# A change to a kernel

A Trainium2 kernel in raw Bass. Each change is traced through the code before it is run; then its result is given, and at the end why.

## The inputs

From the reference program:

~~~python
kernel_name = 'mk_gps_d2_gnn_r16_2b2e33'
~~~

The reference program's inputs, by name, type and shape:

~~~text
x: float32 [3125, 256]
src: int32 [100000]
dst: int32 [100000]
edge_attr_64: float32 [100000, 64]
L0_gnn_Wq: float32 [256, 256]
L0_gnn_Wk: float32 [256, 256]
L0_gnn_Wv: float32 [256, 256]
L0_gnn_W1: float32 [64, 256]
L0_gnn_b1: float32 [256]
L0_gnn_W2: float32 [256, 8]
L0_gnn_b2: float32 [8]
L0_gnn_Wo: float32 [256, 256]
L0_gnn_bo: float32 [256]
L0_mix_w_qkv: float32 [256, 768]
L0_mix_b_qkv: float32 [768]
L0_mix_kln_g: float32 [32]
L0_mix_kln_b: float32 [32]
L0_mix_vln_g: float32 [32]
L0_mix_vln_b: float32 [32]
L0_mix_w1: float32 [256, 256]
L0_mix_b1: float32 [256]
L0_mix_w2: float32 [256, 256]
L0_mix_b2: float32 [256]
L0_ffn_gate_w: float32 [256, 8]
L0_ffn_gate_b: float32 [8]
L0_ffn_w1: float32 [8, 256, 1024]
L0_ffn_b1: float32 [8, 1024]
L0_ffn_w2: float32 [8, 1024, 256]
L0_ffn_b2: float32 [8, 256]
L1_gnn_W1: float32 [256, 256]
L1_gnn_W2: float32 [256, 256]
L1_gnn_b: float32 [256]
L1_mix_Wqkv: float32 [768, 256]
L1_mix_ln1_g: float32 [256]
L1_mix_ln1_b: float32 [256]
L1_mix_W1: float32 [256, 256]
L1_mix_b1: float32 [256]
L1_mix_W2: float32 [256, 256]
L1_mix_b2: float32 [256]
L1_mix_ln2_g: float32 [256]
L1_mix_ln2_b: float32 [256]
L1_ffn_attention_mask: float32 [8, 1, 1, 256]
L1_ffn_wr: float32 [256, 1]
L1_ffn_br: float32 [1]
L1_ffn_w1: float32 [256, 1024]
L1_ffn_b1: float32 [1024]
L1_ffn_w2: float32 [1024, 256]
L1_ffn_b2: float32 [256]
~~~

## The kernel

This version passes the check below. Parts that the changes do not touch are left out, as marked.

~~~python
from contextlib import ExitStack
import concourse.bass as bass
from concourse import mybir
F32 = mybir.dt.float32
BF16 = mybir.dt.bfloat16
F32R = mybir.dt.float32r
I32 = mybir.dt.int32
U16 = mybir.dt.uint16
ALU = mybir.AluOpType
ACT = mybir.ActivationFunctionType
AX_X = mybir.AxisListType.X
N, E, D, H, FE = 3125, 100000, 256, 8, 64
HD = D // H
P = 128
RT = 125
NT = N // RT
EW = 128
ET = 784
UN = 5
# ... lines 20 to 23 left out
QT = 4
NQ = GT // QT
EP = 112
EK = ET // EP
KC = D // P
RW = D + H
PP, PK = 98, 8
# ... lines 31 to 48 left out
MIX = (("query", 0), ("turn", 1), ("query2", 0), ("hidden", 1), ("attend", 0), ("out", 1), ("norm", 0), ("norm2", 1))
EXPERTS, FF = 8, 1024
CAP = -(-5 * N // (4 * EXPERTS))
CAPR = 500
FC = FF // P
TOPK = N // 2 - 1
# ... lines 55 to 60 stand in the diff
        self.kept = kept
def stage(nc, s):
    ctx = ExitStack()
    def sb(name, shape, dt=F32):
        return ctx.enter_context(nc.sbuf_tensor(f"{s}_{name}", shape, dt))
    def ps(name, cols=512):
        return ctx.enter_context(nc.psum_tensor(f"{s}_{name}", [P, cols], F32))
    used = []
    def sem(name, kept=None):
        if kept is not None:
            return kept.enter_context(nc.semaphore(f"{s}_{name}"))
        used.append(ctx.enter_context(nc.semaphore(f"{s}_{name}")))
        return used[-1]
# ... lines 74 to 85 left out
def prepare(nc, K, I):
    ctx, sb, ps, sem = stage(nc, "prep")
    with ctx:
# ... lines 89 to 106 left out
        base = sb("base", [PP, 2])
# ... lines 108 to 133 left out
        psT = [ps(f"psT{i}") for i in range(2)]
# ... lines 135 to 143 left out
        step = sem("step")
# ... lines 145 to 221 left out
            def also(ins):
                nonlocal n
                n += 1
                ins.then_inc(step, 1)
# ... lines 226 to 377 left out
        self.K = K
        self.eps = sb("ln_eps", [RT, 1])
        self.xn = [sb(f"ln_xn{u}", [RT, D]) for u in range(UN)]
        self.xt = [sb(f"ln_xt{u}", [P, KC, RT]) for u in range(UN)]
        self.stats = sb("ln_stats", [RT, NT, 6])
        self.mv = sb("ln_mv", [RT, NT, 2])
        self.dev = sb("ln_dev", [RT, NT])
        self.rdev = sb("ln_rdev", [RT, NT])
        self.psT = [ps(f"ln_psT{b}") for b in range(2)]
        self.eps_set = sem("ln_eps_set")
        self.step = sem("ln_step")
# ... lines 389 to 448 left out
def node_tables(nc, K, I):
    ctx, sb, ps, sem = stage(nc, "tab")
    with ctx:
# ... lines 452 to 457 left out
        eps = sb("eps", [P, 1])
        zero = sb("zero", [P, D])
        blocks = sb("blocks", [P, P])
        norm = Norm(K, sb, ps, sem)
# ... lines 462 to 481 left out
        psS = ps("psS")
# ... lines 483 to 545 left out
        def _(pool):
# ... lines 547 to 555 left out
            bias = bm[:].rearrange("p t n -> p (t n)")
# ... lines 557 to 594 left out
        def _(dve):
# ... lines 596 to 620 left out
            def rest(g, i, u, again):
# ... lines 622 to 670 left out
        def _(pe):
# ... lines 672 to 676 left out
            def products(g, i, u, again):
                xt = norm.xt[u]
# ... lines 679 to 722 left out
def edge_attention(nc, K, I):
    ctx, sb, ps, sem = stage(nc, "edge")
    with ctx:
# ... lines 726 to 728 left out
        b1 = sb("b1", [P, KC])
        w2s = sb("w2s", [P, KC, SW])
        w2f = sb("w2f", [P, P])
        b2 = sb("b2", [P, 1])
# ... lines 733 to 740 left out
        st = sb("st", [P, EW])
# ... lines 742 to 762 left out
        both = sb("both", [RT, D])
# ... lines 764 to 796 left out
        out_done = sem("out_done")
# ... lines 798 to 816 left out
        def _(sp):
# ... lines 818 to 878 left out
            def turn(it):
                for p in group_parts(it):
# ... lines 881 to 884 left out
                    for q in range(NQ):
                        Q = G * NQ + q
# ... lines 887 to 930 left out
        def _(dve):
# ... lines 932 to 992 left out
            def turn(it):
                for p in group_parts(it):
                    G = 2 * it + p
                    more = there(G + 1, EG)
                    for q in range(NQ):
                        Q = G * NQ + q
# ... lines 999 to 1033 left out
        def _(act):
# ... lines 1035 to 1061 left out
            def store(Q, b):
                at = ranks(mybir.EngineType.Activation, Q, 1, 2)
                act.wait_ge(row_ready, QT * (Q + 1))
                part = K.part_d[bass.ds(Q * QT * P, QT * P), :].rearrange("(t s) f -> s t f", s=P)
# ... lines 1066 to 1087 left out
            def turn(it):
                for p in group_parts(it):
                    G = 2 * it + p
                    more = there(G + 1, EG)
                    for q in range(NQ):
                        Q = G * NQ + q
# ... lines 1094 to 1121 left out
        def _(pe):
# ... lines 1123 to 1199 left out
            def turn(it):
                for p in group_parts(it):
                    G = 2 * it + p
                    more = there(G + 1, EG)
                    for q in range(NQ):
                        Q = G * NQ + q
# ... lines 1206 to 1248 left out
def join_attention(nc, K, I):
    ctx, sb, ps, sem = stage(nc, "join")
    with ctx:
# ... lines 1252 to 1266 left out
        JW = RW + H
        rhs = sb("rhs", [EP, EK, JW])
        high = sb("high", [EP, EK, JW], F32R)
        rest = sb("rest", [EP, EK, JW], F32R)
        drow = sb("drow", [EP, ET])
        mask = sb("mask", [EP, EK, EP, EK], F32R)
# ... lines 1273 to 1278 left out
        base = sb("base", [EP, EK, RW])
        row = sb("row", [RT, NT, RW])
        den = [sb(f"den{b}", [RT, H]) for b in range(2)]
        rden = [sb(f"rden{b}", [RT, H]) for b in range(2)]
        outn = [sb(f"outn{b}", [RT, D]) for b in range(2)]
        outt = [sb(f"outt{b}", [P, KC, RT]) for b in range(2)]
        psS = [ps(f"psS{b}") for b in range(3)]
        psF = ps("psF")
        psT = [ps(f"psT{b}") for b in range(2)]
# ... lines 1288 to 1290 left out
        step = sem("step")
# ... lines 1292 to 1305 left out
        joined = sem("joined")
        scaled = sem("scaled")
        base_ready = sem("base_ready")
# ... lines 1309 to 1314 left out
        out_done = sem("out_done")
# ... lines 1316 to 1508 left out
def route_experts(nc, K, I):
    ctx, sb, ps, sem = stage(nc, "route")
    with ctx:
        gw = sb("gw", [P, KC, EXPERTS])
        gb = sb("gb", [RT, EXPERTS])
        zero = sb("zero", [RT, 4, D])
        xall = sb("xall", [RT, NT, D])
        eps = sb("eps", [RT, 1])
        stats = sb("stats", [RT, NT, 6])
        mv = sb("mv", [RT, NT, 2])
        dev = sb("dev", [RT, NT])
        rdev = sb("rdev", [RT, NT])
        xt = [sb(f"xt{u}", [P, KC, RT]) for u in range(UN)]
# ... lines 1522 to 1535 left out
        base = sb("base", [RT, EXPERTS])
# ... lines 1537 to 1544 left out
        psT = [ps(f"psT{b}") for b in range(2)]
# ... lines 1546 to 1552 left out
        moments = sem("moments")
# ... lines 1554 to 1560 left out
        step = sem("step")
# ... lines 1562 to 1564 left out
        exp_ready = sem("exp_ready")
# ... lines 1566 to 1594 left out
        def _(dve):
            n = 0
            def also(ins):
                nonlocal n
                n += 1
                ins.then_inc(step, 1)
# ... lines 1601 to 1609 left out
            def normalise(g):
                own = slice(g * UN, (g + 1) * UN)
# ... lines 1612 to 1621 left out
            def route(g):
                own = slice(g * UN, (g + 1) * UN)
# ... lines 1624 to 1672 left out
        def _(act):
            act.wait_ge(eps_set, 1)
            def deviations(g):
                own = slice(g * UN, (g + 1) * UN)
# ... lines 1677 to 1723 left out
        self.K, self.I = K, I
# ... lines 1725 to 1741 left out
        self.step = sem("it_step")
# ... lines 1743 to 1748 left out
        K, e3 = self.K, "(p k) -> p k"
# ... lines 1750 to 1754 left out
        K = self.K
        n = 0
        def also(ins):
            nonlocal n
            n += 1
            ins.then_inc(self.step, 1)
# ... lines 1761 to 1773 left out
        also(dve.scalar_tensor_tensor(out=self.pick[:, :, 2 * EW:PW], in0=hi.rearrange(k3, j=EW), scalar=-float(RT),
                                      in1=src.rearrange(k3, j=EW), op0=ALU.mult, op1=ALU.add))
# ... lines 1776 to 1793 left out
        K = self.K
# ... lines 1795 to 1824 left out
        self.b2 = sb(f"{s}_b2", [rt, nb * D])
# ... lines 1826 to 1834 left out
class Degrees:
    CH, CT, HW = 7, 14, 32
    def __init__(self, K, sb, ps, sem):
        self.K = K
        self.lo = [sb(f"deg_lo{b}", [EW, self.CT, RT], BF16) for b in range(2)]
        self.hi = [sb(f"deg_hi{b}", [EW, self.CT, self.HW], BF16) for b in range(2)]
        self.part = sb("deg_part", [P, RT])
# ... lines 1842 to 1867 left out
    def dve_keep(self, dve):
        ident, n = self.K.ident, 0
# ... lines 1870 to 1884 left out
        self.K, self.tiles, self.rt, self.out = K, tiles, rt, out
        self.row = K.xrow[0:rt, 0:tiles, :]
        self.own = sb("end_own", [rt, tiles, D])
# ... lines 1888 to 1897 left out
        K = self.K
# ... lines 1899 to 1927 left out
def networks(nc, K, I, s, units, rt, weights, bias1, bias2, func, src, dst, count=False, final=False, ahead=None):
    ctx, sb, ps, sem = stage(nc, s)
# ... lines 1930 to 1933 left out
    with ctx:
        nw = 1 if shared else 2
        A = ahead if ahead is not None else Ahead(K, s, sb, sem, nw, nb, rt)
        w1, w2, b1r, b2, w_in, b_in = A.w1, A.w2, A.b1r, A.b2, A.w_in, A.b_in
        b1 = sb("b1", [P, nb * FC])
# ... lines 1939 to 1946 left out
        psT = [ps(f"psT{b}") for b in range(KC)]
# ... lines 1948 to 2123 left out
def message_tables(nc, K, I):
    ctx, sb, ps, sem = stage(nc, "mtab")
    with ctx:
# ... lines 2127 to 2131 left out
        eps = sb("eps", [RT, 1])
        stats = sb("stats", [RT, NT, 6])
        mv = sb("mv", [RT, NT, 2])
        dev = sb("dev", [RT, NT])
        rdev = sb("rdev", [RT, NT])
        frow = [sb(f"frow{u}", [RT, D]) for u in range(UN)]
        low = sb("low", [RT, D])
# ... lines 2139 to 2146 left out
        psT = [ps(f"psT{b}") for b in range(2)]
        psK = [ps(f"psK{b}") for b in range(3)]
        psV = [ps(f"psV{b}") for b in range(2)]
        psS = ps("psS")
# ... lines 2151 to 2161 left out
        moments = sem("moments")
# ... lines 2163 to 2173 left out
        low_ready = sem("low_ready")
        exp_ready = sem("exp_ready")
# ... lines 2176 to 2178 left out
        step = sem("step")
# ... lines 2180 to 2228 left out
        def _(dve):
# ... lines 2230 to 2264 left out
            def values(i):
# ... lines 2266 to 2268 left out
                dve.tensor_scalar(low[:], psK[i % 3][0:RT, 0:D], 0.0, None, ALU.min).then_inc(low_ready, 1)
            def keys(i):
                dve.wait_ge(exp_ready, i + 1)
# ... lines 2272 to 2286 left out
            for c in range(KC):
                dve.tensor_tensor(K.mkv[:, c, :], psS[:, c * P:(c + 1) * P], blocks[:], ALU.mult).then_inc(step, 1)
            dve.tensor_copy(ksum[:], psS[:, KC * P:KC * P + KC]).then_inc(step, 1)
            dve.wait_ge(step, 3)
            for c in range(KC):
                dve.tensor_scalar(K.mks[:, c, :], headcol[:, c, :], ksum[:, c:c + 1], None, ALU.mult).then_inc(step, 1)
        @block.scalar
        def _(act):
            act.activation(root[:], K.deg[:], ACT.Sqrt).then_inc(root_ready, 1)
            def scale(i):
                act.wait_ge(row_in[i % UN], 16 * (i // UN + 1))
                act.activation(row[i % UN][:], row[i % UN][:], ACT.Copy, scale=K.prob[:, i:i + 1]).then_inc(scaled, 1)
            def deviation(g):
                own = slice(g * UN, (g + 1) * UN)
                if g == 0:
                    act.wait_ge(eps_set, 1)
                act.wait_ge(moments, (g + 1) * UN)
                act.activation(dev[:, own], mv[:, own, 1], ACT.Sqrt, bias=eps[:]).then_inc(dev_ready, 1)
            def first(i):
# ... lines 2306 to 2310 left out
                act.activation(frow[i % UN][:], K.xrow[:, i, :], ACT.Copy, scale=K.rdeg[:, i:i + 1]).then_inc(frow_ready, 1)
                act.activation(K.fp[:, i, 0, :], K.xrow[:, i, :], ACT.Copy, scale=K.rdeg[:, i:i + 1]).then_inc(first_ready, 1)
            def keep_turned(i):
                act.wait_ge(turned, i + 1)
                act.activation(K.xt[:, :, i * RT:(i + 1) * RT],
                               psT[i % 2][:, 0:KC * RT].rearrange("p (c n) -> p c n", c=KC), ACT.Copy).then_inc(xt_kept, 1)
            def second(i):
                act.wait_ge(less_first, i + 1)
                act.activation(K.fp[:, i, 1, :], frow[i % UN][:], ACT.Copy).then_inc(second_ready, 1)
            def values(i):
# ... lines 2321 to 2323 left out
                act.activation(vv[i % UN][:], psV[i % 2][0:RT, 0:D], ACT.Copy).then_inc(vv_ready, 1)
            def exponential(i):
                act.wait_ge(low_ready, i + 1)
                if i:
                    act.wait_ge(kk_ready, i)
                act.activation(expk[:], low[:], ACT.Exp).then_inc(exp_ready, 1)
# ... lines 2330 to 2338 left out
        def _(pe):
# ... lines 2340 to 2360 left out
            def accumulate(i):
                pe.wait_ge(kk_ready, i + 1)
                pe.wait_ge(vv_ready, i + 1)
                for c in range(KC):
                    kc = kk[i % UN][:, c * P:(c + 1) * P]
                    pe.matmul(psS[:, c * P:(c + 1) * P], kc, vv[i % UN][:, c * P:(c + 1) * P], start=False, stop=False,
                              skip_group_check=True)
                    m = pe.matmul(psS[:, KC * P + c:KC * P + c + 1], kc, K.ones[0:RT, 0:1], start=False,
                                  stop=i == NT - 1 and c == KC - 1, skip_group_check=True)
                m.then_inc(summed, 1)
            for s in range(STEPS + 1):
                for part, lag in ((accumulate, SUM), (turn, NORM), (key_value, KV)):
                    if tile_of(s, lag) is not None:
                        part(s - lag)
def edge_messages(nc, K, I):
    ctx, sb, ps, sem = stage(nc, "msg")
    with ctx:
        lo_t = sb("lo_t", [EW, IB * P], BF16)
        code_t = sb("code_t", [EW, IB * P], BF16)
        lom = [sb(f"lom{j}", [EW, -(-n // 2), RT, 2], BF16) for j, (_, n) in enumerate(BATCHES)]
        com = [sb(f"com{j}", [EW, -(-n // 2), IC, 2], BF16) for j, (_, n) in enumerate(BATCHES)]
# ... lines 2382 to 2391 stand in the diff
        den = sb("den", [RT, H])
        rden = sb("rden", [RT, H])
        t1 = sb("t1", [RT, D])
        t2 = sb("t2", [RT, D])
        t4 = sb("t4", [RT, D])
        x1 = [sb(f"x1{b}", [RT, D]) for b in range(3)]
# ... lines 2398 to 2400 left out
        st = [sb(f"st{b}", [RT, 6]) for b in range(2)]
        mv = [sb(f"mv{b}", [RT, 2]) for b in range(2)]
        dev = [sb(f"dev{b}", [RT, 1]) for b in range(2)]
        rdev = [sb(f"rdev{b}", [RT, 1]) for b in range(2)]
# ... lines 2405 to 2419 left out
        query_done = sem("query_done")
        qexp_ready = sem("qexp_ready")
        attend_done = sem("attend_done")
        dev1_ready = sem("dev1_ready")
        step_a = sem("step_a")
        x1_turned = sem("x1_turned")
        residual = sem("residual")
        x1t_ready = sem("x1t_ready")
        hidden_done = sem("hidden_done")
        mh_ready = sem("mh_ready")
        out_done = sem("out_done")
        dev2_ready = sem("dev2_ready")
# ... lines 2432 to 2439 left out
        def places(gl, b):
            at_turn = gl * NB + b
            for j in range(UN):
                for k, (what, later) in enumerate(MIX):
                    if at_turn == (j * GL * NB + k * GL * NB // len(MIX)) // UN:
                        yield what, j, later
# ... lines 2446 to 2454 left out
                turn(it)
            turn(UN - 1)
        def held(j):
# ... lines 2458 to 2463 stand in the diff
                sp.dma_start(gb[:, k, :], bcast_row(I[name], RT)).then_inc(w_in, 16)
            load_cols(sp, b1[:], I["L1_mix_b1"], w_in)
            sp.dma_start(b2[:], bcast_row(I["L1_mix_b2"], RT)).then_inc(w_in, 16)
# ... lines 2467 to 2475 left out
        def _(pe):
# ... lines 2477 to 2500 left out
            def mix(it, what, j, later):
                T = it * UN + j - later
                if what == "query":
                    wait(pe, step_a, MA * (T - 1) + 5)
                    for co in range(KC):
                        for c in range(KC):
                            m = pe.matmul(ps_m[:, co * RT:(co + 1) * RT], K.wqkv_t[:, c, co * P:(co + 1) * P],
                                          K.xt[:, c, bass.ds(T * RT, RT)], start=c == 0, stop=c == KC - 1)
                    m.then_inc(query_done, 1)
                if what == "attend":
                    pe.wait_ge(step_a, MA * T + 2)
                    for c in range(KC):
                        pe.matmul(ps_m[0:RT, c * P:(c + 1) * P], qe[:, c, :], K.mkv[:, c, :], start=True, stop=True)
                    for c in range(KC):
                        m = pe.matmul(ps_m[0:RT, D:D + H], qe[:, c, :], K.mks[:, c, :], start=c == 0, stop=c == KC - 1)
                    m.then_inc(attend_done, 1)
                if what == "turn":
                    pe.wait_ge(step_a, MA * (T + 1))
                    wait(pe, step_b, MD * (T - 1) + 1)
                    for c in range(KC):
                        m = pe.transpose(ps_n[:, c * RT:(c + 1) * RT], x1[held(j - later)][:, c * P:(c + 1) * P],
                                         K.ident[0:RT, 0:RT])
                    m.then_inc(x1_turned, 1)
                if what == "hidden":
                    pe.wait_ge(x1t_ready, T + 1)
                    for co in range(KC):
                        for c in range(KC):
                            m = pe.matmul(ps_n[:, co * RT:(co + 1) * RT], K.w1_t[:, c, co * P:(co + 1) * P], x1t[:, c, :],
                                          start=c == 0, stop=c == KC - 1)
                    m.then_inc(hidden_done, 1)
                if what == "out":
                    pe.wait_ge(mh_ready, KC * (T + 1))
                    for c in range(KC):
                        m = pe.matmul(ps_n[0:RT, 0:D], mh[:, c, :], K.w2_t[:, c, :], start=c == 0, stop=c == KC - 1)
                    m.then_inc(out_done, 1)
            def turn(it):
                for gl in range(GL):
# ... lines 2538 to 2541 left out
                    for h in range(NT):
                        for k in range(3):
                            m = pe.matmul(ps_o[gl % 3][0:GR, 0:D], at[gl % 3][:, h, :], K.fp[:, h, k, :],
                                          start=h == 0 and k == 0, stop=h == NT - 1 and k == 2)
                        if h % 3 == 0 and h // 3 < NB:
# ... lines 2547 to 2561 stand in the diff
            def add_bias(it, what, j, later):
                T = it * UN + j - later
                if what == "hidden":
                    pool.wait_ge(x1_turned, T + 1)
                    pool.tensor_tensor(x1[held(j - later)][:], x1[held(j - later)][:], b2[:], ALU.add).then_inc(residual, 1)
            def turn(it):
# ... lines 2568 to 2579 stand in the diff
                act.wait_ge(code_turned, r + 1)
                for k, out in enumerate((code_t, lo_t)):
                    act.activation(turned_to(out, r), turned_from(k, r), ACT.Copy).then_inc(codes_act, 1)
            act.wait_ge(w_in, W_IN)
            def keep(g, gl, b):
# ... lines 2585 to 2588 left out
                act.activation(at[gl % 3][:, :, IR * i0:IR * (i0 + n)].rearrange("p h (i r) -> p h i r", r=IR),
                               ps_a[(NB * gl + b) % 3][0:RT, 0:n * IC].rearrange("p (i h r) -> p h i r", i=n, r=IR),
                               ACT.Copy).then_inc(at_ready, 1)
            def mix(it, what, j, later):
                T = it * UN + j - later
                if what == "query":
                    act.wait_ge(step_a, MA * T + 1)
                    act.activation(qexp[:], qlow[:], ACT.Exp).then_inc(qexp_ready, 1)
                if what == "attend":
                    act.wait_ge(step_a, MA * T + 8)
                    act.activation(dev[0][:], mv[0][:, 1:2], ACT.Sqrt, bias=eps[:, 0:1]).then_inc(dev1_ready, 1)
                if what == "turn":
                    act.wait_ge(x1_turned, T + 1)
                    act.activation(x1t[:], ps_n[:, 0:KC * RT].rearrange("p (c n) -> p c n", c=KC), ACT.Copy).then_inc(x1t_ready, 1)
                if what == "hidden":
                    act.wait_ge(hidden_done, T + 1)
                    for c in range(KC):
                        act.activation(mh[:, c, :], ps_n[:, c * RT:(c + 1) * RT], ACT.Gelu, bias=b1[:, c:c + 1]).then_inc(mh_ready, 1)
                if what == "out":
                    act.wait_ge(step_b, MD * T + 3)
                    act.activation(dev[1][:], mv[1][:, 1:2], ACT.Sqrt, bias=eps[:, 1:2]).then_inc(dev2_ready, 1)
            def turn(it):
                for gl in range(GL):
                    g = it * GL + gl
                    more = there(g + 1, UN * GL)
                    for b in range(NB):
# ... lines 2615 to 2621 stand in the diff
                    act.activation(rows[gl % 3][:], ps_o[gl % 3][0:GR, 0:D], ACT.Copy).then_inc(row_ready, 1)
# ... lines 2623 to 2631 stand in the diff
            dve.tensor_copy(twice[:], K.colb[:, 0:RT].unsqueeze(2).to_broadcast([EW, RT, 2])).then_inc(twice_ready, 1)
            dve.wait_ge(twice_ready, 1)
            for r in range(0, TB, 2):
# ... lines 2635 to 2639 left out
            def marks(g, j):
# ... lines 2641 to 2643 left out
                for out, width, digit in ((lom[j], RT, lo_t), (com[j], IC, code_t)):
                    dve.tensor_tensor(out[:], twice[:, 0:width, :].unsqueeze(1).to_broadcast([EW, n2, width, 2]),
                                      digit[:, bass.ds(g * GI + i0, 2 * n2)].rearrange("e (k j) -> e k j", j=2).unsqueeze(2)
# ... lines 2647 to 2650 left out
            def mix(it, what, j, later):
                T = it * UN + j - later
                xi = K.xrow[:, bass.ds(T, 1), :].rearrange("p o d -> p (o d)")
                def then_a(n, ins):
                    ins.then_inc(step_a, 1)
                    dve.wait_ge(step_a, MA * T + n)
                def then_b(n, ins):
                    ins.then_inc(step_b, 1)
                    dve.wait_ge(step_b, MD * T + n)
                if what == "query":
                    dve.wait_ge(query_done, T + 1)
# ... lines 2662 to 2667 left out
                if what == "attend":
                    dve.wait_ge(attend_done, T + 1)
# ... lines 2670 to 2678 left out
                if what == "norm":
                    dve.wait_ge(dev1_ready, T + 1)
# ... lines 2681 to 2685 left out
                if what == "out":
                    dve.wait_ge(residual, T + 1)
                    dve.wait_ge(out_done, T + 1)
# ... lines 2689 to 2692 left out
                if what == "norm2":
                    dve.wait_ge(dev2_ready, T + 1)
                    then_b(4, dve.reciprocal(rdev[1][:], dev[1][:]))
                    then_b(5, dve.scalar_tensor_tensor(out=t4[:], in0=t3[:], scalar=mv[1][:, 0:1], in1=gb[:, 2, :],
                                                       op0=ALU.subtract, op1=ALU.mult))
                    then_b(6, dve.scalar_tensor_tensor(out=t4[:], in0=t4[:], scalar=rdev[1][:], in1=gb[:, 3, :],
# ... lines 2699 to 2701 left out
            def turn(it):
                for gl in range(GL):
                    g = it * GL + gl
                    for b in range(NB):
                        if b % 2 == 0:
                            n = len(BATCHES) + b // 2 + AHEAD
# ... lines 2708 to 2719 stand in the diff
        w1 = sb("w1", [P, KC, D])
        w2 = sb("w2", [P, KC, D])
        b = sb("b", [RT, D])
        drow = sb("drow", [EP, ET])
        space = K.fp[:].rearrange("p i t d -> p (i t d)").bitcast(F32)
        mask = sb("mask", [EP, EK, EP, EK], F32R)
        high = sb("high", [EP, EK, D], F32R)
        rest = sb("rest", [EP, EK, D], F32R)
        edge0 = space[0:EP, 4 * UN * D:4 * UN * D + EK * D].rearrange("e (k d) -> e k d", k=EK)
        base = space[0:EP, 4 * UN * D + EK * D:4 * UN * D + 2 * EK * D].rearrange("e (k d) -> e k d", k=EK)
        row = space[0:RT, 0:2 * UN * D].rearrange("p (u d) -> p u d", d=D)
# ... lines 2731 to 2734 left out
        emb2 = [space[0:RT, (2 + v) * UN * D:(3 + v) * UN * D].rearrange("p (u d) -> p u d", d=D) for v in range(2)]
        sqr = [sb(f"sqr{v}", [RT, D]) for v in range(2)]
        nn = sb("nn", [RT, NT])
        nrm = sb("nrm", [RT, NT])
        nrc = sb("nrc", [RT, NT])
        rn = sb("rn", [RT, NT])
# ... lines 2741 to 2746 stand in the diff
        masked = sem("masked")
        high_ready = sem("high_ready")
        rest_ready = sem("rest_ready")
        edge_in = sem("edge_in", kept=K.kept)
        base_in = sem("base_in", kept=K.kept)
        joined = sem("joined")
        base_ready = sem("base_ready")
# ... lines 2754 to 2760 left out
        emb_done = sem("emb_done")
        emb_ready = sem("emb_ready")
        squared = sem("squared")
# ... lines 2764 to 2770 stand in the diff
            load_chunks(sp, w1[:], I["L1_gnn_W1"], w_in)
            load_chunks(sp, w2[:], I["L1_gnn_W2"], w_in)
            sp.dma_start(b[:], bcast_row(I["L1_gnn_b"], RT)).then_inc(w_in, 16)
        @block.gpsimd
        def _(pool):
# ... lines 2776 to 2778 left out
            pool.memset(base, 0.0).then_inc(cleared, 1)
            pool.wait_ge(cleared, 1)
            pool.nop(nofuse=True)
            for k in range(EK):
                pool.indirect_dma_start(base[:, k, :].bitcast(I32), None, K.part1_d,
                                        bass.IndirectOffsetOnAxis(ap=K.bidx[:, k, 1:2], axis=0),
                                        bounds_check=UN * GL * GR - 1, oob_is_err=False).then_inc(base_in, 16)
            for k in range(EK):
                pool.wait_ge(base_ready, k + 1)
                pool.nop(nofuse=True)
                pool.indirect_dma_start(K.part1_d, bass.IndirectOffsetOnAxis(ap=K.bidx[:, k, 1:2], axis=0),
                                        base[:, k, :].bitcast(I32), None,
# ... lines 2791 to 2793 left out
            for i in range(NT):
                if i >= 2 * UN and i % UN == 0:
                    pool.wait_ge(ab_ready, 2 * (i - UN))
                    pool.nop(nofuse=True)
                pool.indirect_dma_start(row[:, i % (2 * UN), :].bitcast(I32), None, K.part1_d,
# ... lines 2799 to 2815 stand in the diff
            def operands(i):
                v = i % 2
                if i % UN == 0:
# ... lines 2819 to 2821 left out
                for k, op in enumerate((ALU.add, ALU.mult)):
                    dve.scalar_tensor_tensor(out=ab[v][k][:], in0=row[:, i % (2 * UN), :], scalar=hrd[:, i:i + 1], in1=K.xrow[:, i, :],
                                             op0=ALU.mult, op1=op).then_inc(ab_ready, 1)
            def embed(i):
                v = i % 2
                dve.wait_ge(emb_done, i + 1)
                dve.tensor_tensor(emb[v][:], psE[v][0:RT, 0:D], b[:], ALU.add).then_inc(emb_ready, 1)
# ... lines 2829 to 2833 left out
            def lengths(g):
# ... lines 2835 to 2838 left out
                dve.reciprocal(rn[:, c], nrc[:, c]).then_inc(rn_step, 1)
# ... lines 2840 to 2843 left out
            for i in range(NT + 2 + UN + 1):
# ... lines 2845 to 2850 left out
                if 0 <= r and r % UN == 0:
                    lengths(r // UN)
                if 0 <= r < NT:
# ... lines 2854 to 2864 stand in the diff
                    act.wait_ge(squared, i - 1)
                act.activation(sqr[i % 2][:], emb2[i // UN % 2][:, i % UN, :], ACT.Square, accum_out=nn[:, i:i + 1]).then_inc(squared, 1)
                if i % UN == UN - 1:
                    g = i // UN
                    act.wait_ge(squared, i + 1)
                    act.activation(nrm[:, g * UN:(g + 1) * UN], nn[:, g * UN:(g + 1) * UN], ACT.Sqrt).then_inc(nrm_ready, 1)
            for i in range(NT):
# ... lines 2872 to 2875 left out
                act.activation(abt[v][:], psT[v][:, 0:2 * KC * RT].rearrange("p (c n) -> p c n", c=2 * KC), ACT.Copy).then_inc(abt_ready, 1)
                if i >= 2:
                    square(i - 2)
            square(NT - 2)
# ... lines 2880 to 2895 stand in the diff
                if i >= 2:
                    pe.wait_ge(abt_ready, i - 1)
                for k in range(2):
                    for c in range(KC):
                        t = pe.transpose(psT[v][:, (KC * k + c) * RT:(KC * k + c + 1) * RT], ab[v][k][:, c * P:(c + 1) * P],
                                         K.ident[0:RT, 0:RT])
                t.then_inc(turned, 1)
            def products(i):
# ... lines 2904 to 2907 left out
                for k, w in enumerate((w1, w2)):
                    for c in range(KC):
                        m = pe.matmul(psE[v][0:RT, 0:D], abt[v][:, KC * k + c, :], w[:, c, :], start=k == 0 and c == 0,
# ... lines 2911 to 2918 left out
def route_topk(nc, K, I, A, weights, bias1, bias2):
    ctx, sb, ps, sem = stage(nc, "topk")
    with ctx:
# ... lines 2922 to 2925 left out
        eps = sb("eps", [RT, 1])
        stats = sb("stats", [RT, NT, 6])
        mv = sb("mv", [RT, NT, 2])
        dev = sb("dev", [RT, NT])
        rdev = sb("rdev", [RT, NT])
# ... lines 2931 to 2937 left out
        low = sb("low", [RT, NT])
        base = [sb(f"base{w}", [RT, 1]) for w in range(2)]
# ... lines 2940 to 2959 left out
        own = sb("own", [TKR, TU * UT])
        gone = sb("gone", [TKR, TU * UT])
        before = [sb(f"before{b}", [TKR, UT, RT]) for b in range(2)]
# ... lines 2963 to 2975 left out
        step = sem("step")
# ... lines 2977 to 3002 left out
        def _(pool):
            pool.memset(onesb[:], 1.0).then_inc(consts, 1)
            pool.iota(slot_i[:], [[1, US]], base=0, channel_multiplier=0).then_inc(consts, 1)
# ... lines 3006 to 3042 left out
            def also(ins):
                nonlocal n
                n += 1
                ins.then_inc(step, 1)
# ... lines 3047 to 3118 left out
        def _(act):
            act.wait_ge(measured, 2 * NT + 1)
            act.activation(dev[:], mv[:, :, 1], ACT.Sqrt, bias=eps[:]).then_inc(dev_ready, 1)
# ... lines 3122 to 3148 left out
def program(nc, I, out):
    ctx = ExitStack()
    with ctx:
        def sb(name, shape, dt=F32):
            return ctx.enter_context(nc.sbuf_tensor(f"all_{name}", shape, dt))
        def dram(name, shape, dt=F32):
            return nc.dram_tensor(f"scratch_{name}", shape, dt).ap()
        K = Kept(ctx)
        K.x = sb("x", [RT, NT, D])
        K.ident = sb("ident", [P, P])
        K.tri = sb("tri", [P, P])
        K.ones = sb("ones", [P, P])
        K.col = sb("col", [P, P])
        K.colb = sb("colb", [P, P], BF16)
        K.row_i = sb("row_i", [P, 1], I32)
        K.rowf = sb("rowf", [P, 1])
        K.rowb = sb("rowb", [P, 1], BF16)
        K.identb = sb("identb", [P, P], BF16)
        K.deg = sb("deg", [RT, NT])
        K.mfirst = sb("mfirst", [P, EG])
        K.mlast = sb("mlast", [P, EG])
        K.part_d = dram("part", [ET * P, RW], I32)
        K.has = sb("has", [RT, NT])
        K.rdeg = sb("rdeg", [RT, NT])
        K.join = sb("join", [EP, EK, 2 * H + 1])
        K.tilebase = sb("tilebase", [P, NT])
        K.prob = sb("prob", [RT, NT])
        K.slot = sb("slot", [RT, NT], I32)
        K.ebuf_d = dram("ebuf", [EXPERTS * CAPR, D])
        K.ey_d = dram("ey", [EXPERTS * CAPR, D])
        K.part1_d = dram("part1", [UN * GL * GR, D], I32)
        K.pick_d = dram("pick", [ET, PW], BF16)
        K.v_d = dram("v", [ET])
        K.ends_d = dram("ends", [ET])
        K.row0_d = dram("row0", [ET])
        K.startp = sb("startp", [RT, NT, 2], I32)
        K.far = sb("far", [1, 2], I32)
        K.bidx = sb("bidx", [EP, EK, 2], I32)
        K.start_d = dram("start", [N + 1, 2], I32)
        K.xn_d = dram("xn", [N, D + 1])
        K.mks = sb("mks", [P, KC, H])
        K.weight = sb("weight", [RT, NT])
        K.mfirst_d = dram("mfirst", [P, EG])
        K.mlast_d = dram("mlast", [P, EG])
        K.src_hi, K.src_lo = (sb(n, [EW, ET], BF16) for n in ("shi", "slo"))
        K.dfirst = sb("dfirst", [EP, EK])
        K.xt = sb("xt", [P, KC, N])
        K.mkv = sb("mkv", [P, KC, P])
        K.kv_d = dram("kv", [N + 1, 2 * D])
        K.qc_d = dram("qc", [QR, 3 * D], BF16)
        K.tile_d = dram("tile", [ET, TW])
        K.seg_d = dram("seg", [ET * EW], BF16)
        K.neg_d = dram("neg", [ET, EW + 1])
        K.cont_d = dram("cont", [ET])
        K.dfirst_d = dram("dfirst", [ET])
        K.code_d = dram("code", [ET])
        K.single_d = dram("single", [ET])
        with ExitStack() as first_layer:
            def sb0(name, shape, dt=F32):
                return first_layer.enter_context(nc.sbuf_tensor(f"first_{name}", shape, dt))
# ... lines 3209 to 3216 left out
        K.pk = sb("pk", [P, IB, PW], BF16)
        K.row0 = sb("row0", [EP, EK])
        K.e0 = sb("e0", [EP, EK], I32)
        layer0_experts(nc, K, I)
        K.wqkv_t = sb("wqkv_t", [P, KC, 3 * D])
        K.w1_t = sb("w1_t", [P, KC, D])
        K.w2_t = sb("w2_t", [P, KC, D])
# ... lines 3224 to 3231 stand in the diff
        K.at = sb("at", [TKR, TU * UT], I32)
        K.to = sb("to", [TKR, TU * UT], I32)
        weights = I["L1_ffn_w1"], I["L1_ffn_w2"]
        bias1, bias2 = I["L1_ffn_b1"].rearrange("(c p) -> c p", p=P), I["L1_ffn_b2"].rearrange("(o d) -> o d", o=1)
        A = Ahead(K, "net1", sb, lambda n: ctx.enter_context(nc.semaphore(f"net1_{n}")), 1, 1, TKR)
        route_topk(nc, K, I, A, weights, bias1, bias2)
        networks(nc, K, I, "ffn1", TU, TKR, weights, bias1, bias2, ACT.Gelu_apprx_tanh, None, out, final=True, ahead=A)
_OUT = ((N, D), "float32")
# ... lines 3240 to 3245 left out
def kernel(**inputs):
# ... lines 3247 to 3263 left out
    shape, dtype = _OUT
# ... lines 3265 to 3268 left out
~~~

## The check

Each version is built for the chip and then run in the instruction-level simulator with its race detector on. The run must end, and the outputs must be finite and agree with the reference within bounds. A version can fail by a data race, a semaphore race, a deadlock, NaN or inf, wrong values, a read of memory that it has not written, or a refusal by the build. The simulator fills memory that was never written with NaN and refuses most reads of bytes that still belong to an earlier tile. The race detector takes semaphore waits and drains, with what follows from them, as order. Queue order serves between TensorE's matmuls and transposes, except in the row-tile case below; on another engine it does not order a compute instruction's write after an earlier compute instruction's read, whatever the distance. It also counts as data races, when nothing orders them, two engines on one PSUM bank and 32-partition quadrant, reads included; two matmuls from different row tiles of one tiling mode into one bank and quadrant; and two Pool instructions in which different Q7 cores both read or both write the same 16 partitions, the cores being counted from each operand's start partition. A wait on an engine's compute instruction covers its earlier compute instructions. Most reads of SBUF or PSUM bytes last written under another tensor's name are refused, padding included.

## Change 1, to the kernel above

~~~diff
--- before.py
+++ after.py
@@ -55,6 +55,7 @@
 UT = 4
 TU = 4
 TKR = -(-TOPK // (UT * TU))
+ML = 5
 assert 3 * UN * GL * GI >= N + ET + 2 * ET and N % RT == 0 and ET * EW >= E and ET % GT == 0 and EG == 2 * NT - 1 and GT * H == P
 class Kept:
     def __init__(self, kept):
@@ -2382,10 +2383,7 @@
         twice = sb("twice", [EW, RT, 2], BF16)
         at = [sb(f"at{a}", [RT, NT, GR], BF16) for a in range(3)]
         rows = [sb(f"rows{a}", [GR, D]) for a in range(3)]
-        gb = sb("gb", [RT, 4, D])
-        b1 = sb("b1", [P, KC])
-        b2 = sb("b2", [RT, D])
-        eps = sb("eps", [RT, 2])
+        gb, b1, b2, eps = K.mix_gb, K.mix_b1, K.mix_b2, K.mix_eps
         qlow = sb("qlow", [P, KC, RT])
         qexp = sb("qexp", [P, KC, RT])
         qe = sb("qe", [P, KC, RT])
@@ -2458,6 +2456,8 @@
             return 2 if j % UN == UN - 1 else j % UN % 2
         def first_tile(it, j, later):
             return isinstance(it, int) and it == 0 and j < later
+        def kept_back(it, j, later):
+            return isinstance(it, int) and it * UN + j - later >= NT - ML
         @block.sync
         def _(sp):
             for k, name in enumerate(("L1_mix_ln1_g", "L1_mix_ln1_b", "L1_mix_ln2_g", "L1_mix_ln2_b")):
@@ -2547,15 +2547,12 @@
                             if more:
                                 count(g + 1, (gl + 1) % GL, h // 3)
                             for what, j, later in places(gl, h // 3):
-                                if not first_tile(it, j, later):
+                                if not first_tile(it, j, later) and not kept_back(it, j, later):
                                     mix(it, what, j, later)
                     m.then_inc(rows_done, 1)
             for b in range(NB):
                 count(0, 0, b)
             loops(pe, turn)
-            for what, later in MIX:
-                if later:
-                    mix(UN, what, 0, later)
         @block.gpsimd
         def _(pool):
             pool.wait_ge(w_in, W_IN)
@@ -2568,12 +2565,9 @@
                 for gl in range(GL):
                     for b in range(NB):
                         for what, j, later in places(gl, b):
-                            if not first_tile(it, j, later):
+                            if not first_tile(it, j, later) and not kept_back(it, j, later):
                                 add_bias(it, what, j, later)
             loops(pool, turn)
-            for what, later in MIX:
-                if later:
-                    add_bias(UN, what, 0, later)
         @block.scalar
         def _(act):
             for r in range(1, TB, 2):
@@ -2615,7 +2609,7 @@
                         if more:
                             keep(g + 1, (gl + 1) % GL, b)
                         for what, j, later in places(gl, b):
-                            if not first_tile(it, j, later):
+                            if not first_tile(it, j, later) and not kept_back(it, j, later):
                                 mix(it, what, j, later)
                     act.wait_ge(rows_done, g + 1)
                     wait(act, rows_out[gl % 3], 16 * (it * (GL // 3) + gl // 3))
@@ -2623,9 +2617,6 @@
             for b in range(NB):
                 keep(0, 0, b)
             loops(act, turn)
-            for what, later in MIX:
-                if later:
-                    mix(UN, what, 0, later)
         @block.vector
         def _(dve):
             dve.memset(eps[:], EPS).then_inc(w_in, 1)
@@ -2708,12 +2699,9 @@
                             if there(g + n // len(BATCHES), UN * GL):
                                 marks(g + n // len(BATCHES), n % len(BATCHES))
                         for what, j, later in places(gl, b):
-                            if not first_tile(it, j, later):
+                            if not first_tile(it, j, later) and not kept_back(it, j, later):
                                 mix(it, what, j, later)
             loops(dve, turn)
-            for what, later in MIX:
-                if later:
-                    mix(UN, what, 0, later)
 def join_messages(nc, K, I):
     ctx, sb, ps, sem = stage(nc, "mjoin")
     with ctx:
@@ -2741,6 +2729,17 @@
         psS = [ps(f"psS{v}") for v in range(4)]
         psT = [ps(f"psT{v}") for v in range(2)]
         psE = [ps(f"psE{v}") for v in range(2)]
+        part = [(psT + psE)[j // 2][:, j % 2 * D:(j % 2 + 1) * D] for j in range(ML)]
+        own = K.pk[:].rearrange("p c w -> p (c w)").bitcast(F32)[:, 0:2 * ML * D].rearrange("p (n d) -> p n d", d=D)
+        low = [own[:, j, 0:KC * RT].rearrange("p (c n) -> p c n", c=KC) for j in range(ML)]
+        qe = [own[:, ML + j, 0:KC * RT].rearrange("p (c n) -> p c n", c=KC) for j in range(ML)]
+        x1 = space[0:RT, 2 * UN * D:(2 * UN + ML) * D].rearrange("p (u d) -> p u d", d=D)
+        den = sb("den", [RT, ML, H])
+        rden = sb("rden", [RT, ML, H])
+        st = sb("st", [RT, 2, ML, 6])
+        mv = sb("mv", [RT, 2, ML, 2])
+        dev = sb("dev", [RT, 2, ML])
+        rdev = sb("rdev", [RT, 2, ML])
         w_in = sem("w_in")
         drow_in = sem("drow_in")
         cleared = sem("cleared")
@@ -2764,7 +2763,25 @@
         nrm_ready = sem("nrm_ready")
         rn_step = sem("rn_step")
         x_ready = sem("x_ready")
+        query_done = sem("query_done")
+        low_ready = sem("low_ready")
+        exp_ready = sem("exp_ready")
+        qe_ready = sem("qe_ready")
+        attend_done = sem("attend_done")
+        step = sem("step")
+        moments1 = sem("moments1")
+        dev1_ready = sem("dev1_ready")
+        x1_ready = sem("x1_ready")
+        x1_turned = sem("x1_turned")
+        x1t_ready = sem("x1t_ready")
+        hidden_done = sem("hidden_done")
+        mh_ready = sem("mh_ready")
+        out_done = sem("out_done")
+        moments2 = sem("moments2")
+        dev2_ready = sem("dev2_ready")
         block = ctx.enter_context(nc.Block())
+        def pair(j):
+            return min(j // 2 * 2 + 2, ML)
         @block.sync
         def _(sp):
             sp.dma_start(drow[:], bcast_row(K.dfirst_d, EP)).then_inc(drow_in, 16)
@@ -2799,17 +2816,83 @@
                                         bass.IndirectOffsetOnAxis(ap=K.startp[:, i, 1:2], axis=0)).then_inc(row_in[i // UN], 16)
         @block.vector
         def _(dve):
+            n = 0
+            def also(ins):
+                nonlocal n
+                n += 1
+                ins.then_inc(step, 1)
+            def settle():
+                dve.wait_ge(step, n)
+            def turned_part(j):
+                return part[j][:, 0:KC * RT].rearrange("p (c n) -> p c n", c=KC)
             dve.tensor_tensor(hrd[:], K.has[:], K.rdeg[:], ALU.mult).then_inc(hrd_ready, 1)
+            for j in range(ML):
+                dve.wait_ge(query_done, pair(j))
+                dve.tensor_scalar(low[j], turned_part(j), 0.0, None, ALU.min).then_inc(low_ready, 1)
+            for j in range(ML):
+                dve.wait_ge(exp_ready, j + 1)
+                dve.scalar_tensor_tensor(out=qe[j], in0=turned_part(j), scalar=0.0, in1=low[j],
+                                         op0=ALU.max, op1=ALU.add).then_inc(qe_ready, 1)
             dve.wait_ge(drow_in, 16)
             same_owner(dve, K, drow, mask, masked)
             dve.wait_ge(edge_in, 16 * EK)
             for k in range(EK):
                 dve.wait_ge(high_ready, k + 1)
                 dve.tensor_tensor(rest[:, k, :], edge0[:, k, :], high[:, k, :].bitcast(F32), ALU.subtract).then_inc(rest_ready, 1)
+            def add_base(ks):
+                for k in ks:
+                    dve.wait_ge(joined, k + 1)
+                    dve.tensor_tensor(base[:, k, :], base[:, k, :], psS[k % 4][0:EP, 0:D], ALU.add).then_inc(base_ready, 1)
+            def moments(r, sem):
+                for j in range(ML):
+                    also(dve.bn_stats(st[:, r, j, :], x1[:, j, :]))
+                settle()
+                for j in range(ML):
+                    dve.bn_aggr(mv[:, r, j, :], st[:, r, j, :]).then_inc(sem, 1)
+            def norm(r):
+                also(dve.reciprocal(rdev[:, r, :], dev[:, r, :]))
+                for j in range(ML):
+                    also(dve.scalar_tensor_tensor(out=x1[:, j, :], in0=x1[:, j, :], scalar=mv[:, r, j, 0:1],
+                                                  in1=K.mix_gb[:, 2 * r, :], op0=ALU.subtract, op1=ALU.mult))
+                settle()
+            dve.wait_ge(attend_done, ML)
+            also(dve.tensor_scalar(den[:].rearrange("p j h -> p (j h)"), psE[1][0:RT, 0:ML * H], 1e-6, None, ALU.add))
+            settle()
+            also(dve.reciprocal(rden[:], den[:]))
+            settle()
+            for j in range(ML):
+                also(dve.tensor_tensor(x1[:, j, :].rearrange("p (h d) -> p h d", h=H),
+                                       part[j][0:RT, :].rearrange("p (h d) -> p h d", h=H),
+                                       rden[:, j, :].unsqueeze(2).to_broadcast([RT, H, HD]), ALU.mult))
+            settle()
+            also(dve.tensor_tensor(x1[:], x1[:], K.xrow[:, NT - ML:NT, :], ALU.add))
+            settle()
+            moments(0, moments1)
             dve.wait_ge(base_in, 16 * EK)
-            for k in range(EK):
-                dve.wait_ge(joined, k + 1)
-                dve.tensor_tensor(base[:, k, :], base[:, k, :], psS[k % 4][0:EP, 0:D], ALU.add).then_inc(base_ready, 1)
+            add_base((0, 1))
+            dve.wait_ge(dev1_ready, 1)
+            norm(0)
+            for j in range(ML):
+                dve.scalar_tensor_tensor(out=x1[:, j, :], in0=x1[:, j, :], scalar=rdev[:, 0, j:j + 1], in1=K.mix_gb[:, 1, :],
+                                         op0=ALU.mult, op1=ALU.add).then_inc(x1_ready, 1)
+            add_base((2, 3, 4))
+            dve.wait_ge(x1_turned, ML)
+            also(dve.tensor_tensor(x1[:], x1[:], K.mix_b2[:].unsqueeze(1).to_broadcast([RT, ML, D]), ALU.add))
+            add_base((5, 6))
+            settle()
+            for j in range(ML):
+                dve.wait_ge(out_done, pair(j))
+                also(dve.tensor_tensor(x1[:, j, :], x1[:, j, :], part[j][0:RT, :], ALU.add))
+            settle()
+            moments(1, moments2)
+            dve.wait_ge(dev2_ready, 1)
+            norm(1)
+            for j in range(ML):
+                also(dve.scalar_tensor_tensor(out=x1[:, j, :], in0=x1[:, j, :], scalar=rdev[:, 1, j:j + 1], in1=K.mix_gb[:, 3, :],
+                                              op0=ALU.mult, op1=ALU.add))
+            settle()
+            also(dve.tensor_tensor(K.x[:, NT - ML:NT, :], K.x[:, NT - ML:NT, :], x1[:], ALU.add))
+            settle()
             dve.wait_ge(hrd_ready, 1)
             dve.wait_ge(own_ready, NT)
             dve.wait_ge(w_in, 48)
@@ -2854,11 +2937,30 @@
                     residual(r)
         @block.scalar
         def _(act):
+            for j in range(ML):
+                act.wait_ge(low_ready, j + 1)
+                act.activation(low[j], low[j], ACT.Exp).then_inc(exp_ready, 1)
             act.wait_ge(edge_in, 16 * EK)
             for k in range(EK):
                 act.activation(high[:, k, :], edge0[:, k, :], ACT.Copy).then_inc(high_ready, 1)
-            for i in range(NT):
+            def mask_own(i):
                 act.activation(K.xrow[:, i, :], K.xrow[:, i, :], ACT.Copy, scale=K.has[:, i:i + 1]).then_inc(own_ready, 1)
+            for i in range(10):
+                mask_own(i)
+            act.wait_ge(moments1, ML)
+            act.activation(dev[:, 0, :], mv[:, 0, :, 1], ACT.Sqrt, bias=K.mix_eps[:, 0:1]).then_inc(dev1_ready, 1)
+            for j in range(ML):
+                act.wait_ge(x1_turned, pair(j))
+                act.activation(low[j], part[j][:, 0:KC * RT].rearrange("p (c n) -> p c n", c=KC), ACT.Copy).then_inc(x1t_ready, 1)
+            for j in range(ML):
+                act.wait_ge(hidden_done, pair(j))
+                for c in range(KC):
+                    act.activation(qe[j][:, c, :], part[j][:, c * RT:(c + 1) * RT], ACT.Gelu, bias=K.mix_b1[:, c:c + 1]
+                                   ).then_inc(mh_ready, 1)
+            for i in range(10, NT):
+                mask_own(i)
+            act.wait_ge(moments2, ML)
+            act.activation(dev[:, 1, :], mv[:, 1, :, 1], ACT.Sqrt, bias=K.mix_eps[:, 1:2]).then_inc(dev2_ready, 1)
             def square(i):
                 act.wait_ge(emb_ready, 2 * i + 2)
                 if i >= 2:
@@ -2880,16 +2982,50 @@
             square(NT - 1)
         @block.tensor
         def _(pe):
+            def join(ms):
+                for m in ms:
+                    if m >= 4:
+                        pe.wait_ge(base_ready, m - 3)
+                    for k in range(EK):
+                        pe.matmul(psS[m % 4][0:EP, 0:D], mask[:, k, :, m], high[:, k, :], start=k == 0, stop=False)
+                        t = pe.matmul(psS[m % 4][0:EP, 0:D], mask[:, k, :, m], rest[:, k, :], start=False, stop=k == EK - 1)
+                    t.then_inc(joined, 1)
+            for j in range(ML):
+                for co in range(KC):
+                    for c in range(KC):
+                        t = pe.matmul(part[j][:, co * RT:(co + 1) * RT], K.wqkv_t[:, c, co * P:(co + 1) * P],
+                                      K.xt[:, c, (NT - ML + j) * RT:(NT - ML + j + 1) * RT], start=c == 0, stop=c == KC - 1)
+                t.then_inc(query_done, 1)
+            for j in range(ML):
+                pe.wait_ge(qe_ready, pair(j))
+                for c in range(KC):
+                    pe.matmul(part[j][0:RT, c * P:(c + 1) * P], qe[j][:, c, :], K.mkv[:, c, :], start=True, stop=True)
+                for c in range(KC):
+                    t = pe.matmul(psE[1][0:RT, j * H:(j + 1) * H], qe[j][:, c, :], K.mks[:, c, :], start=c == 0, stop=c == KC - 1)
+                t.then_inc(attend_done, 1)
             pe.wait_ge(masked, EK)
             pe.wait_ge(high_ready, EK)
             pe.wait_ge(rest_ready, EK)
-            for m in range(EK):
-                if m >= 4:
-                    pe.wait_ge(base_ready, m - 3)
-                for k in range(EK):
-                    pe.matmul(psS[m % 4][0:EP, 0:D], mask[:, k, :, m], high[:, k, :], start=k == 0, stop=False)
-                    t = pe.matmul(psS[m % 4][0:EP, 0:D], mask[:, k, :, m], rest[:, k, :], start=False, stop=k == EK - 1)
-                t.then_inc(joined, 1)
+            join((0, 1, 2, 3))
+            for j in range(ML):
+                pe.wait_ge(x1_ready, pair(j))
+                for c in range(KC):
+                    t = pe.transpose(part[j][:, c * RT:(c + 1) * RT], x1[:, j, c * P:(c + 1) * P], K.ident[0:RT, 0:RT])
+                t.then_inc(x1_turned, 1)
+            join((4,))
+            for j in range(ML):
+                pe.wait_ge(x1t_ready, pair(j))
+                for co in range(KC):
+                    for c in range(KC):
+                        t = pe.matmul(part[j][:, co * RT:(co + 1) * RT], K.w1_t[:, c, co * P:(co + 1) * P], low[j][:, c, :],
+                                      start=c == 0, stop=c == KC - 1)
+                t.then_inc(hidden_done, 1)
+            join((5, 6))
+            for j in range(ML):
+                pe.wait_ge(mh_ready, KC * pair(j))
+                for c in range(KC):
+                    t = pe.matmul(part[j][0:RT, :], qe[j][:, c, :], K.w2_t[:, c, :], start=c == 0, stop=c == KC - 1)
+                t.then_inc(out_done, 1)
             def turn(i):
                 v = i % 2
                 pe.wait_ge(ab_ready, 2 * i + 2)
@@ -3224,8 +3360,15 @@
         K.xrow = sb("xrow", [RT, NT, D])
         K.fp = sb("fp", [RT, NT, 3, D], BF16)
         message_tables(nc, K, I)
-        edge_messages(nc, K, I)
-        join_messages(nc, K, I)
+        with ExitStack() as mixing:
+            def sb1(name, shape, dt=F32):
+                return mixing.enter_context(nc.sbuf_tensor(f"mix_{name}", shape, dt))
+            K.mix_gb = sb1("gb", [RT, 4, D])
+            K.mix_b1 = sb1("b1", [P, KC])
+            K.mix_b2 = sb1("b2", [RT, D])
+            K.mix_eps = sb1("eps", [RT, 2])
+            edge_messages(nc, K, I)
+            join_messages(nc, K, I)
         K.xw = K.fp[:].rearrange("p i t d -> p i (t d)").bitcast(F32)[:, :, 0:D]
         K.chosen = K.xt[0:TKR].rearrange("p c n -> p (c n)")[:, 0:TU * UT * (D + 1)].rearrange("p (t d) -> p t d", d=D + 1)
         K.chosen_in = [ctx.enter_context(nc.semaphore(f"chosen_in{u}")) for u in range(TU)]
~~~

### Trace

1. The hunks in diff order.
- `ML = 5` is added.
- The edge stage takes `gb, b1, b2, eps` from `K.mix_*` instead of its own tensors.
- `kept_back` is added, and the PE, Pool, ACT and DVE turns skip those tiles. The four tails `mix(UN, ...)` / `add_bias(UN, ...)` go.
- The join stage gains `part` (halves of psT0, psT1, psE0), `own`/`low`/`qe` over `K.pk`, `x1` over `K.fp`, six small tensors, 16 semaphores and `pair`.
- DVE, ACT and PE of the join stage gain the mix of tiles 20..24, woven between `add_base`, `mask_own` and `join`.
- `program` wraps both stages in `mixing` with four tensors.

2. Is each tile mixed exactly once? NT = 25, so `it * UN + j - later >= 20` skips only at the integer `it` = 4. There T = 20 + j - later, and only j = 0, later = 1 survives (T = 19: turn, hidden, out, norm2). Its later = 0 parts ran at it = 3, j = 4. Register-valued turns reach T = 19 at most. The removed tails were T = 24, and the join stage covers 20..24. `add_bias` for T = 19 runs at it = 4, so `residual` reaches 20 for DVE's wait. Waits such as `MA * (T - 1) + 5` look back only, so no surviving wait needs a skipped increment.

3. Do the views fit? `own` needs 2·5·256 = 2560 fp32. `lo_t` holds IB·128 codes for UN·GL·GI items. The assert `3 * UN * GL * GI >= 5477` gives at least 1826 items, so IB ≥ 15. PW = 3·EW = 384, from the `2 * EW:PW` slice paired with `j=EW`. 15·384 bf16 = 2880 fp32, which is enough. In `space` (25·768/2 = 9600 fp32) `row` is 0..2560, `x1` 2560..3840, `emb2[0]` 2560..3840, `edge0` 5120..6912 and `base` 6912..8704. Only `emb2[0]` overlaps `x1`, and it is needed after the embeds begin. The last use of `x1` is the K.x add, followed by `settle()`, before any `operands` or `embed`.

4. SBUF total in the join stage, in bytes. The persistent tensors: x 25600, xrow 25600, fp 38400, xt 25000, pk 11520 (IB = 15), wqkv/w1/w2 10240, the hi/lo pair 3136, four P×P fp32 2048, mkv 1024, the others about 2500; together 145070. The join stage: w1, w2, b 5120, drow 3136, mask 21952, high and rest 14336, sqr 2048, norms 400; with hrd, ab, abt and emb of the left-out lines inferred from use, about 10244. That gives 57236. New: 4096 + 8 + 1024 + 8, then 160 + 160 + 240 + 80 + 40 + 40, about 5856. The sum is 208162, plus perhaps 1.2 KB of rounding, against about 208 KiB usable ("SBUF — State Buffer" in the Trainium skill). It fits by about 3.5 KB, resting on the inferred ab/abt/emb. PSUM stays at 8 banks.

5. Query phase. PE writes part0 and part1 (psT0), part2 and part3 (psT1), part4 (psE0), each with `query_done`. Could DVE read a bank that PE still writes? DVE waits `pair(j)` = 2, 2, 4, 4, 5, so both halves of a bank are complete. Within a bank each group finishes before the next `start`. By the Trainium skill's PSUM page this clears bits and not data, so finished halves survive. ACT's in-place Exp waits `low_ready` j + 1; DVE's `qe[j]` waits `exp_ready` j + 1.

6. Attend phase. PE waits `qe_ready` 2, 2, 4, 4, 5 before rewriting part[j], so DVE's reads of that bank, the earlier `low` reads included, are over. The denominators go to psE[1] columns 8j..8j+7, a bank that nothing else touches yet. DVE reads only after `attend_done` 5. The den, reciprocal, product and residual steps are each separated by `settle()`, whose `n` equals the `step` increments issued so far.

7. `K.xrow`: ACT scales it in place while DVE adds tiles 20..24 unscaled. Before `moments1` ACT touches tiles 0..9 only. Tiles 10..24 follow its wait for `moments1` = 5, which comes after DVE's add and its settle. Ordered, and the unscaled value is the one used.

8. Norm 0. `mv` is written by `bn_aggr` without a step increment; is DVE's read ordered? DVE waits `dev1_ready`, which ACT raises after `moments1` = 5, so the order follows. `rdev` and the first `x1` product are settled before use. The second product raises `x1_ready` to 5.

9. Transpose and hidden. PE waits `x1_ready` pair(j) and overwrites part[j], whose DVE readers settled earlier. ACT copies to `low[j]` after `x1_turned` pair(j); the old readers of `low` (DVE for `qe`) precede through `moments1`. PE's hidden matmuls wait `x1t_ready` pair(j), so ACT has left that bank. Gelu waits `hidden_done` pair(j) and overwrites `qe[j]`, whose PE readers precede through `attend_done`. The out matmuls wait `mh_ready` 4, 4, 8, 8, 10. DVE's sum waits `out_done` 2, 2, 4, 4, 5. No bank has two engines at once.

10. DVE's in-place `x1 + b2` follows `x1_turned` = 5. PE reads `x1` before that, and DVE's own `x1_ready` writes are covered through PE. It is settled before the out sum.

11. Deadlock. PE: join 0..3, transposes, join 4 (`base_ready` ≥ 1), hidden, joins 5 and 6 (≥ 2, ≥ 3), out. DVE: `add_base` 0, 1 needs `joined` 2; norm 0; `add_base` 2..4 needs `joined` 5, which PE reaches once all `x1_ready` are up; then 5 and 6 need `joined` 7. PE's hidden needs only ACT's copies, and ACT at that point needs `moments1` and `x1_turned`. `base_ready` 3 precedes DVE's `x1_turned` wait. ACT's masks 10..24 come after Gelu, and DVE waits `own_ready` only after the mix. No cycle.

12. psS reuse: m = 4, 5, 6 overwrite banks 0, 1, 2 after `base_ready` 1, 2, 3, as DVE's reads require. Later PE writes to psT and psE follow `ab_ready`, raised by DVE after its last mix read.

13. Arithmetic against the edge version: step counts 5, 8 and 11 for `step_a` match product, aggregate and norm. `mix_gb` rows 0, 1, 2, 3 are used in order, b2 is added after the transpose, and `norm2` uses `gb` 2 and 3. The final lines 2699-2701 and the 1e-6 line are left out; an add into `K.x` is consistent with what remains.

14. Operand rules: every Vector instruction takes at most one PSUM input, all operands start at partition 0, PSUM writes come from PE as fp32, and Pool touches none of it. The mix parameters are written in the edge stage under the names read here and live until `mixing` closes after the join.

15. Weighing: no fault was found. The riskiest new access is the sharing of psT/psE bank halves between PE, ACT and DVE, closed by `pair(j)` in every wait. What remains open is the SBUF margin and the unseen final lines. The forecast is a pass.

Verdict before the run: it passes the check (chance of passing: 84 in 100).

### Result

The version passed the check.

## Why change 1 passed

A near version failed with a data race:

~~~text
PsumBankConflict: PSUM bank conflict (core 0): DVE READ(mjoin_psT0) and the earlier PE WRITE(mjoin_psT0) both use PSUM bank 4, partitions 0-31, and nothing orders them: the earlier instruction is PE instruction #13173 and engine DVE is only synchronized with PE instructions through #13169.
Prior Instruction I-21598 :  PE Matmult out=[dt.float32@mjoin_psT0_set+381:[[512, 128], [1, 125]]] in=[dt.float32@all_xt_set+5750:[[6250, 128], [1, 125]], dt.float32@all_wqkv_t_set+896:[[1536, 128], [1, 128]]] start_tensor_calc=False stop_tensor_calc=True tile_size=(128, 128) tile_position=(0, 0)  update:S[mjoin_query_done]++1
[cut]
~~~

From that version to this one (the hunks that bear on the fault; one other is left out):

~~~diff
--- before.py
+++ after.py
@@ -2781,4 +2781,6 @@
         dev2_ready = sem("dev2_ready")
         block = ctx.enter_context(nc.Block())
+        def pair(j):
+            return min(j // 2 * 2 + 2, ML)
         @block.sync
         def _(sp):
@@ -2826,5 +2828,5 @@
             dve.tensor_tensor(hrd[:], K.has[:], K.rdeg[:], ALU.mult).then_inc(hrd_ready, 1)
             for j in range(ML):
-                dve.wait_ge(query_done, j + 1)
+                dve.wait_ge(query_done, pair(j))
                 dve.tensor_scalar(low[j], turned_part(j), 0.0, None, ALU.min).then_inc(low_ready, 1)
             for j in range(ML):
@@ -2880,5 +2882,5 @@
             settle()
             for j in range(ML):
-                dve.wait_ge(out_done, j + 1)
+                dve.wait_ge(out_done, pair(j))
                 also(dve.tensor_tensor(x1[:, j, :], x1[:, j, :], part[j][0:RT, :], ALU.add))
             settle()
@@ -2949,8 +2951,8 @@
             act.activation(dev[:, 0, :], mv[:, 0, :, 1], ACT.Sqrt, bias=K.mix_eps[:, 0:1]).then_inc(dev1_ready, 1)
             for j in range(ML):
-                act.wait_ge(x1_turned, j + 1)
+                act.wait_ge(x1_turned, pair(j))
                 act.activation(low[j], part[j][:, 0:KC * RT].rearrange("p (c n) -> p c n", c=KC), ACT.Copy).then_inc(x1t_ready, 1)
             for j in range(ML):
-                act.wait_ge(hidden_done, j + 1)
+                act.wait_ge(hidden_done, pair(j))
                 for c in range(KC):
                     act.activation(qe[j][:, c, :], part[j][:, c * RT:(c + 1) * RT], ACT.Gelu, bias=K.mix_b1[:, c:c + 1]
@@ -2996,5 +2998,5 @@
                 t.then_inc(query_done, 1)
             for j in range(ML):
-                pe.wait_ge(qe_ready, j + 1)
+                pe.wait_ge(qe_ready, pair(j))
                 for c in range(KC):
                     pe.matmul(part[j][0:RT, c * P:(c + 1) * P], qe[j][:, c, :], K.mkv[:, c, :], start=True, stop=True)
@@ -3013,5 +3015,5 @@
             join((4,))
             for j in range(ML):
-                pe.wait_ge(x1t_ready, j + 1)
+                pe.wait_ge(x1t_ready, pair(j))
                 for co in range(KC):
                     for c in range(KC):
@@ -3021,5 +3023,5 @@
             join((5, 6))
             for j in range(ML):
-                pe.wait_ge(mh_ready, KC * (j + 1))
+                pe.wait_ge(mh_ready, KC * pair(j))
                 for c in range(KC):
                     t = pe.matmul(part[j][0:RT, :], qe[j][:, c, :], K.w2_t[:, c, :], start=c == 0, stop=c == KC - 1)
~~~

The easiest place to break is that `part` puts two tiles in one PSUM bank: `part[0]` and `part[1]` are halves of `psT[0]`. The rule comes from the check and from the Trainium skill's PSUM page: two engines on one bank and 32-partition quadrant must be ordered, even at disjoint columns.

The near version waited `dve.wait_ge(query_done, j + 1)`. At j = 0 DVE could read `part[0]` while PE was still writing `part[1]`. The message names that pair. The write lands at column 381 = 256 + 125 and reads `all_xt` at 5750 = 3125 + 21·125, so it is tile 21, j = 1, co = 1, c = 1. DVE was synchronized only through #13169, four matmuls before #13173, which is the end of j = 0.

With `min(j // 2 * 2 + 2, ML)` the waits are 2, 2, 4, 4, 5, so PE has finished both halves before DVE reads either. The same count keeps ACT off the bank until PE's `x1_turned` and `hidden_done` writes are complete, and keeps PE off it until the readers behind `qe_ready`, `x1t_ready` and `mh_ready` (4, 4, 8, 8, 10) are done. `out_done` does so for DVE's last sum. Those later pairs, each with the old count alone, are not run.

On a chip. No chip run of this version is shown, and a pass in the simulator leaves that open.

The trace in hindsight. The forecast was right. Step 5 decided it: "DVE waits `pair(j)` = 2, 2, 4, 4, 5, so both halves of a bank are complete". Step 15 is false in "`pair(j)` in every wait": `low_ready` and `exp_ready` are waited at `j + 1`, and DVE waits `attend_done` and `x1_turned` at `ML`, which covers all five tiles. Step 13 rested on left-out lines: the value of `MA`, so its "11", and the operations behind counts 5 and 8 are not printed. Steps 3 and 4 inferred the sizes of `K.pk`, `ab`, `abt` and `emb`. The pass settles the SBUF margin and the left-out end of `norm2` for the build and the simulator.

To carry over. When a change packs two work items into halves of one PSUM bank and pipelines them across engines, check that each cross-engine wait that orders accesses to that bank covers the neighbour half too, not only the item being read or written.
